# A change to a kernel

A Trainium2 kernel in raw Bass. Each change is traced through the code before it is run; then its result is given, and at the end why.

## The inputs

The reference program's inputs, by name, type and shape:

~~~text
L0_attn_u: float32 [2, 2048, 128]
L0_attn_in_proj_w: float32 [642, 128]
L0_attn_conv_w: float32 [384, 4]
L0_attn_conv_b: float32 [384]
L0_attn_conv_w_bw: float32 [384, 4]
L0_attn_conv_b_bw: float32 [384]
L0_attn_dt_bias: float32 [2]
L0_attn_dt_bias_bw: float32 [2]
L0_attn_A_log: float32 [2]
L0_attn_A_b_log: float32 [2]
L0_attn_D: float32 [2]
L0_attn_D_b: float32 [2]
L0_attn_norm_w: float32 [256]
L0_attn_out_proj_w: float32 [128, 256]
L0_ffn_gate_w: float32 [8, 128]
L0_ffn_gate_b: float32 [8]
L0_ffn_expert_bias: float32 [8]
L0_ffn_w1: float32 [8, 128, 512]
L0_ffn_b1: float32 [8, 512]
L0_ffn_w2: float32 [8, 512, 128]
L0_ffn_b2: float32 [8, 128]
L0_c: float32 [2, 128]
L0_wmod: float32 [128, 768]
~~~

## The kernel

This version passes the check below. Parts that the changes do not touch are left out, as marked.

~~~python
from contextlib import ExitStack
import numpy as np
import concourse.bass as bass
from concourse import mybir
F32 = mybir.dt.float32
BF16 = mybir.dt.bfloat16
ALU = mybir.AluOpType
ACT = mybir.ActivationFunctionType
AX_X = mybir.AxisListType.X
P = 128
B, L, DM = 2, 2048, 128
NH, HD, NS = 2, 128, 64
# ... lines 13 to 17 left out
TPB = L // P
BT = 4
BLK = BT * P
NBLK = TPB // BT
NG = 3
STEPS = 2 * NBLK
CHUNKS = STEPS * BT
# ... lines 25 to 38 left out
NSTEP = B * STEPS
NCH = B * CHUNKS
# ... lines 41 to 43 left out
LAST = NSTEP - 1
# ... lines 45 to 48 left out
def chunk_of(Q):
    b, q = divmod(Q, CHUNKS)
# ... lines 51 to 60 left out
def out_at(S, lag):
    b, s = divmod(S - lag, STEPS)
    if S < lag:
        return None
    if s > NBLK:
        return NBLK * b + s - NBLK - 1
    return NBLK * b - 1 if s == 0 and b >= 1 else None
# ... lines 68 to 70 left out
NORM_AT = {(2, 2): 0, (3, 0): 1, (3, 2): 2, (4, 0): 3}
# ... lines 72 to 74 left out
def side_order():
# ... lines 76 to 87 left out
    yield ("erow", 0)
    for S in range(NSTEP):
        A, A1, g, g1, g2 = proj_at(S), gate_at(S), out_at(S, 0), out_at(S, 1), out_at(S, 2)
        b, s = divmod(S, STEPS)
        nxt = b + 1 if b + 1 < B else None
        for j in range(BT):
            if S == LAST:
                for key in ((("lg", g2),), (("yT", g, 0), ("yT", g, 1), ("rk", g2)), (("o", g), ("h2", g1)),
# ... lines 96 to 101 left out
            if g2 is not None and j == 0:
                yield ("lg", g2)
# ... lines 104 to 108 left out
            if A1 is not None and j == 2:
                yield ("z", A1, 0)
            if g2 is not None and j == 2:
                yield ("rk", g2)
            if g is not None and j == 3:
                yield ("o", g)
            if A1 is not None and j == 3:
                yield ("z", A1, 1)
            if g1 is not None and j == 3:
                yield ("h2", g1)
            if nxt is not None:
                if (s, j) in STEPSIZE_AT:
# ... lines 121 to 129 stand in the diff
                ("rk", last)):
        yield key
USE = {}
for _key in side_order():
    USE[_key] = len(USE)
LATE = 1000
for _bank, _key in enumerate((("yT", B * NBLK - 1, 1), ("o", B * NBLK - 1, 0), ("o", B * NBLK - 1, 1))):
    USE[_key] = LATE + _bank
def build(nc, u, w_xbc, w_zdt, conv_w, conv_b, dt_bias, a_log, d_skip, norm_w, w_out, gate_w, gate_b,
          w1, w2, b2, c_t, wmod, out):
    ctx = ExitStack()
    with ctx:
# ... lines 142 to 145 left out
        bank = [ctx.enter_context(nc.psum_tensor(f"bank{i}", [P, 512], F32)) for i in range(8)]
        NQ = 2 * NH * TPB
        W = NH * TPB
# ... lines 149 to 163 left out
        row = sb("row", [P, B, 4, DM])
# ... lines 165 to 208 left out
        e0rep = sb("e0rep", [P, 2, 3, W])
        er = sb("er", [3 * W, 2 * P])
        esplit = sb("esplit", [3 * W, 2, 2 * P], BF16)
        eparts = sb("eparts", [3 * W, B, 2, P], BF16)
# ... lines 213 to 283 left out
        s_eparts = sem("s_eparts")
# ... lines 285 to 300 left out
        s_ys = sem("s_ys")
# ... lines 302 to 305 left out
        s_yz = sem("s_yz")
# ... lines 307 to 385 left out
        def side(u):
            return bank[u - LATE] if u >= LATE else bank[6 + u % 2]
        def full(u):
            return s_lfull[u - LATE] if u >= LATE else s_full[u % 2]
        def free(u):
            return s_lfree[u - LATE] if u >= LATE else s_free[u % 2]
# ... lines 392 to 397 left out
        def wait_full(eng, u):
            eng.wait_ge(full(u), 1 if u >= LATE else u // 2 + 1)
        def wait_free(eng, u):
            eng.wait_ge(free(u), 1 if u >= LATE else u // 2 + 1)
# ... lines 402 to 415 left out
        def _(sp_):
# ... lines 417 to 437 left out
            sp_.wait_ge(s_tap, HALO * NH * NSTEP)
            sp_.wait_ge(s_tapb, HALO * NSTEP)
            sp_.dma_start(w2s[:, :, :, :], w2).then_inc(s_wf, 16)
            sp_.wait_ge(s_yz, NCH)
# ... lines 442 to 473 left out
        def _(pool):
# ... lines 475 to 510 left out
            for c in range(3):
                pv = pick[c * W:(c + 1) * W, :, :].rearrange("k t (h n) -> k t h n", h=NH)
# ... lines 513 to 553 left out
            def decay_rows(Q):
                b, d, t = chunk_of(Q)
                if Q % CHUNKS == 0:
# ... lines 557 to 564 left out
            def norms(b, d, t0, t1, squares):
                hold(pool, s_sq, squares)
# ... lines 567 to 571 left out
            def forward_norms(g, j0=0, j1=BT):
                b, i = divmod(g, NBLK)
                norms(b, 0, BT * i + j0, BT * i + j1, CHUNKS * b + TPB + BT * i + j1)
            def table_constants():
                hold(pool, s_tap, HALO * NH * NSTEP)
                hold(pool, s_tapb, HALO * NSTEP)
# ... lines 578 to 592 left out
            def second_norm(g):
# ... lines 594 to 600 left out
                pool.tensor_tensor(rows[:, r:r + BT, 0:DM], rows[:, r:r + BT, 0:DM],
                                   row[:, b, 2, :].unsqueeze(1).broadcast_to([P, BT, DM]), ALU.mult).then_inc(s_h2a, 1)
            def shift(g):
                b, r = g // NBLK, (g % RB) * BT
                hold(pool, s_h2a, g + 1)
                pool.tensor_tensor(rows[:, r:r + BT, 0:DM], rows[:, r:r + BT, 0:DM],
                                   row[:, b, 1, :].unsqueeze(1).broadcast_to([P, BT, DM]), ALU.add).then_inc(s_h2, 1)
# ... lines 608 to 615 left out
            def scatter(g):
                hold(pool, s_h2, g + 1)
                if g == LASTG:
                    wait_free(pool, USE["o", g, 0])
                    wait_free(pool, USE["o", g, 1])
                else:
                    wait_free(pool, USE["o", g])
                hold_dma(pool, s_pos, g + 1)
                for j in range(BT):
                    k = (g % RB) * BT + j
                    pool.indirect_dma_start(routed[:, :], bass.IndirectOffsetOnAxis(ap=rowat[:, k, :].bitcast(mybir.dt.uint32), axis=0),
                                            rows[:, k, :], None).then_inc(s_scat[g % RB], 16)
            def cut_b2():
                hold(pool, s_b2in, 16)
                pool.memset(b2one[:, :], 0.0).then_inc(s_b2, 1)
                pool.tensor_copy(b2p[:, :, :], b2r[:, :, :]).then_inc(s_b2, 1)
                hold(pool, s_b2, 2)
                pool.tensor_tensor(b2r[:, :, :], b2r[:, :, :], b2p[:, :, :], ALU.subtract).then_inc(s_b2, 1)
                hold(pool, s_b2, 3)
                pool.tensor_copy(b2p[32:64, :, :], b2r[32:64, :, :]).then_inc(s_b2, 1)
                pool.tensor_copy(b2p[64:96, :, :], b2r[64:96, :, :]).then_inc(s_b2, 1)
                hold(pool, s_b2, 5)
                pool.tensor_tensor(b2r[64:96, :, :], b2r[64:96, :, :], b2p[64:96, :, :], ALU.subtract).then_inc(s_b2, 1)
                hold(pool, s_b2, 6)
                pool.tensor_copy(b2p[64:96, :, :], b2r[64:96, :, :]).then_inc(s_b2, 1)
                for k in range(3):
                    pool.memset(b2one[32 * k:32 * k + 1, :], 1.0).then_inc(s_b2, 1)
                hold(pool, s_b2, 10)
            for Q in range(LA):
                decay_rows(Q)
            raw_bc_there(1)
            taps_bc(1, 2)
            taps_bc(1, 1)
            for Q in range(NCH):
                S, j = divmod(Q, BT)
                b, s = divmod(S, STEPS)
                g, g1, g2 = out_at(S, 0), out_at(S, 1), out_at(S, 2)
                nxt = b + 1 if b + 1 < B else None
                if j == 0 and g is not None:
# ... lines 655 to 662 stand in the diff
                    reciprocal_deviation(NBLK * nxt + RSTD_AT[s, j])
                if j == 1 and g1 is not None:
                    second_deviation(g1)
                    if g1 < TAILG:
                        second_norm(g1)
                if j == 2 and g1 is not None:
                    if g1 < TAILG:
                        shift(g1)
                    numbers(g1)
                if j == 2 and S + 2 < NSTEP:
                    raw_bc_there(S + 2)
# ... lines 674 to 681 stand in the diff
                    if j == 2:
                        forward_norms(LASTG, 0, 2)
                        scatter(g2)
# ... lines 685 to 692 stand in the diff
            numbers(LASTG)
            scatter(LASTG - 1)
            scatter(LASTG)
            def token_numbers(s):
                hold(pool, s_rb[s % RR], 16 * (s // RR + 1))
                if s >= 4:
                    hold(pool, s_out[s % 4], 16 * (s // 4))
                pool.tensor_copy(tok[:, s % 4, :], rr[:, s % RR, 2 * DM:2 * DM + 1]).then_inc(s_tok, 1)
            def put(s):
                hold(pool, s_ob, s + 1)
                hold(pool, s_tok, s + 1)
                pool.indirect_dma_start(out_rows, bass.IndirectOffsetOnAxis(ap=tok[:, s % 4, :].bitcast(mybir.dt.uint32), axis=0),
# ... lines 705 to 713 left out
        def _(act):
            act.wait_ge(s_mod, 32)
            act.activation(csil[:, :], ct_in[:, :], ACT.Silu).then_inc(s_csil, 1)
            def modulate(A):
# ... lines 718 to 723 left out
                act.activation(hT[:, NBLK - 1 - i, :], side(u)[:, :], ACT.Identity, bias=modc[:, 0, b:b + 1],
                               scale=modc[:, 1, b:b + 1]).then_inc(free(u), 1)
            def keep_raw(A, g):
# ... lines 727 to 730 left out
                act.activation(raw[:, g, c0:c0 + BLK], side(u)[:, :], ACT.Copy).then_inc(free(u), 1)
            def tanh_z(A, m):
# ... lines 733 to 737 left out
                act.activation(zt[:, :], side(u)[:, :], ACT.Tanh, scale=0.5).then_inc(s_zt, 1)
            def softplus_exp(b):
                act.wait_ge(s_spe, b * 4 + 1)
                act.activation(sp[:, 2, :], sp[:, 1, :], ACT.Exp, scale=-1.0).then_inc(s_spe, 1)
            def softplus_log(b):
                act.wait_ge(s_spe, b * 4 + 3)
                act.activation(sp[:, 4, :], sp[:, 3, :], ACT.Ln).then_inc(s_spe, 1)
            def decay_tables(b):
                u = USE["pfx", b]
                wait_full(act, u)
                act.activation(etab[:, b, :, :], side(u)[:, 0:2 * NQ].rearrange("p (k c) -> p k c", k=2), ACT.Exp)
# ... lines 749 to 754 stand in the diff
                if S >= 1:
                    act.wait_ge(s_bc, S)
                act.activation(accb[:, :], raw[:, NH, at_raw(b, k):at_raw(b, k) + BLK], ACT.Identity,
                               bias=cb[:, d, NH:NG], scale=cw[:, d, NH, KC - 1:KC]).then_inc(s_tap0b, 1)
            def tap0_x(S, g):
                b, d, k = step_of(S)
                X = NH * S + g
                wait_free(act, USE["raw", NBLK * b + NBLK - 1 - k, g])
                if X >= 1:
                    act.wait_ge(s_gx, X)
                act.activation(bank[1][:, :], raw[:, g, at_raw(b, k):at_raw(b, k) + BLK], ACT.Identity,
# ... lines 766 to 771 left out
            def tanh_x(S, g):
                if S >= 2:
                    act.wait_ge(s_sk, BT * (S - 1))
                act.wait_ge(s_tap, HALO * (NH * S + g + 1))
                act.activation(cx[:, S % 2, g, :], bank[1][:, :], ACT.Tanh).then_inc(s_th, 1)
            def keep_b(S):
                act.wait_ge(s_bc, S + 1)
                if S >= 2:
                    act.wait_ge(s_sg, BT * (S - 1))
                act.activation(bb[0:NS, S % 2, :], cc[0:NS, S % 2, :], ACT.Copy).then_inc(s_bb, 1)
            def c_over_b(S):
                act.wait_ge(s_bb, S + 1)
                act.activation(cc[0:NS, S % 2, :], cc[NS:2 * NS, S % 2, :], ACT.Copy).then_inc(s_cc, 1)
            def tokens_major(Q):
                b, d, t = chunk_of(Q)
                act.wait_ge(s_tx, Q + 1)
                if Q % CHUNKS == 0:
                    act.wait_ge(s_a, b + 1)
                    wait_free(act, USE["pfx", b])
                if Q >= TM:
                    act.wait_ge(s_ys, Q - TM + 1)
                for h in range(NH):
                    act.activation(xt[:, Q % TM, h * HD:(h + 1) * HD], bank[0][:, h * HD:(h + 1) * HD], ACT.Copy,
                                   scale=dtv[:, b, col(d, h, t)])
                for h in range(NH):
                    last = act.activation(bs[:, Q % TM, h, h, :], bank[0][:, DI:DI + NS], ACT.Copy,
                                          scale=etab[:, b, 1, col(d, h, t)])
                last.then_inc(s_xt, 1)
            def decays(Q):
                act.wait_ge(s_sg, Q + 1)
                if Q >= 2:
                    act.wait_ge(s_m, Q - 1)
                act.activation(es[:, Q % 2, :, :], bank[2 + Q % 2][:, 0:DI].rearrange("p (h i) -> p h i", h=NH),
                               ACT.Exp).then_inc(s_e, 1)
# ... lines 806 to 808 left out
            def squares(Q):
                b, d, t = chunk_of(Q)
                act.wait_ge(s_yz, Q + 1)
                if Q >= 1:
                    act.wait_ge(s_sq, Q)
                act.activation(junk[:, :], gated(Q), ACT.Square, accum_out=ssq[:, b, d, t:t + 1]).then_inc(s_sq, 1)
            def forward(g, j0=0, j1=BT):
                b, i = divmod(g, NBLK)
                act.wait_ge(s_rn, b * (NBLK + 1) + i + 2 + j0 // 2)
                for j in range(j0, j1):
                    last = act.activation(yzf[:, g % 2, j, :], yzf[:, g % 2, j, :], ACT.Copy,
                                          scale=rn[:, b, 0, BT * i + j:BT * i + j + 1])
                last.then_inc(s_y1, 1)
            def out_T(g, m):
# ... lines 823 to 826 left out
                act.activation(yT[:, 2 * m:2 * m + 2, :], side(u)[:, :].rearrange("p (j c) -> p j c", j=2),
                               ACT.Copy).then_inc(free(u), 1)
            def second_T(g):
# ... lines 830 to 833 left out
                act.activation(h2c[:, :, :], side(u)[:, :].rearrange("p (j c) -> p j c", j=BT),
                               ACT.Copy).then_inc(free(u), 1)
# ... lines 836 to 850 left out
            act.wait_ge(s_pmod, 2)
            for b in range(B):
                last = act.activation(row[:, b, :, :], bank[2 + b][:, :].rearrange("p (k c) -> p k c", k=4), ACT.Copy)
            last.then_inc(s_row, 1)
            tanh_z(0, 0)
            tanh_z(0, 1)
            tanh_x(0, 0)
            softplus_exp(0)
            softplus_log(0)
            tap0_x(0, 1)
            tanh_bc(0)
# ... lines 862 to 912 stand in the diff
                    keep_raw(A, 0)
# ... lines 914 to 919 stand in the diff
                        out_T(g, 1)
                    if j == 2:
                        forward(LASTG, 0, 2)
                        second_T(g1)
                    continue
                if g is not None and j == 2:
                    out_T(g, 0)
                    out_T(g, 1)
                if A1 is not None and j == 2:
                    tanh_z(A1, 0)
                if A1 is not None and j == 3:
                    tanh_z(A1, 1)
                if g1 is not None and j == 3:
                    second_T(g1)
                if nxt is not None:
                    if (s, j) in MOD_AT:
# ... lines 936 to 944 stand in the diff
            second_T(LASTG - 1)
            second_T(LASTG)
            act.wait_ge(s_nexti, 1)
            act.wait_ge(s_fill0, NFILL0)
            pad_rows(act, ACT_PADS, s_pad_act)
            def rows_T(s):
                act.wait_ge(s_eT, s + 1)
                if s >= 2:
                    act.wait_ge(s_h1, s - 1)
                act.activation(hTs[:, s % 2, :], bank[s % 2][:, 0:P], ACT.Copy).then_inc(s_eTc, 1)
            def rectify_low(s):
# ... lines 956 to 971 left out
        def _(pe):
            def turn(A):
                u = USE["xT", A]
                take(pe, u)
                for j in range(BT):
                    pe.wait_ge(s_xn, BT * A + j + 1)
                    last = pe.transpose(side(u)[:, j * P:(j + 1) * P], xn[:, j, :], ident[:, :])
                last.then_inc(full(u), 1)
            def step_sizes(b):
# ... lines 981 to 984 left out
                for t in range(TPB):
                    last = pe.matmul(side(u)[:, NDT * t:NDT * (t + 1)], hT[:, t // BT, (t % BT) * P:(t % BT + 1) * P],
                                     wz[:, DI:ZW], start=True, stop=True)
                last.then_inc(full(u), 1)
            def some_step_sizes(b, i):
# ... lines 990 to 992 left out
                for j in range(BT):
                    last = pe.matmul(side(u)[:, NDT * j:NDT * (j + 1)], hT[:, NBLK - 1 - i, j * P:(j + 1) * P],
                                     wz[:, DI:ZW], start=True, stop=True)
                last.then_inc(full(u), 1)
            def sums(b):
# ... lines 998 to 1000 left out
                for d in range(2):
                    for k, m in enumerate((incl[:, d, :], strict[:, d, :])):
                        pe.matmul(side(u)[:, k * NQ + d * W:k * NQ + (d + 1) * W], m, av[:, b, d * W:(d + 1) * W],
                                  start=True, stop=True)
                    for h in range(NH):
                        last = pe.matmul(side(u)[h * NS:(h + 1) * NS, 2 * NQ + d * TPB:2 * NQ + (d + 1) * TPB],
                                         ones[:, 0:NS], av[:, b, d * W + h * TPB:d * W + (h + 1) * TPB],
                                         start=True, stop=True)
                last.then_inc(full(u), 1)
            def start_rows(b):
                u = USE["erow", b]
                take(pe, u)
                pe.wait_ge(s_rep, b + 1)
                for d in range(2):
                    last = pe.transpose(side(u)[0:3 * W, d * P:(d + 1) * P], e0rep[:, d].rearrange("p c k -> p (c k)"),
                                        ident[:, :])
                last.then_inc(full(u), 1)
            def project(A, g):
# ... lines 1019 to 1021 left out
                pe.matmul(side(u)[:, :], wx[:, g * P:(g + 1) * P], hT[:, NBLK - 1 - A % NBLK, :],
                          start=True, stop=True).then_inc(full(u), 1)
            def project_z(A, m):
                u = USE["z", A, m]
                take(pe, u)
                for j in range(2):
                    c0 = (2 * m + j) * P
                    last = pe.matmul(side(u)[:, j * DI:(j + 1) * DI], hT[:, NBLK - 1 - A % NBLK, c0:c0 + P], wz[:, 0:DI],
                                     start=True, stop=True)
                last.then_inc(full(u), 1)
            def prepare(Q):
                b, d, t = chunk_of(Q)
                S, j = divmod(Q, BT)
                c0 = (t % BT) * P
                tx, sg = bank[0], bank[2 + Q % 2]
# ... lines 1037 to 1044 stand in the diff
                    pe.transpose(tx[:, h * HD:(h + 1) * HD], cx[:, S % 2, h, c0:c0 + P], ident[:, :])
                pe.transpose(tx[:, DI:DI + P], bb[:, S % 2, c0:c0 + P], ident[:, :]).then_inc(s_tx, 1)
                if Q >= 2:
# ... lines 1048 to 1053 stand in the diff
                pe.wait_ge(s_L, Q + 1)
                for h in range(NH):
                    last = pe.matmul(sg[:, h * P:(h + 1) * P], lseg[:, Q % LA, h, :], incl[:, d, :],
                                     start=False, stop=True, skip_group_check=True)
                last.then_inc(s_sg, 1)
                if Q >= 2:
                    pe.wait_ge(s_S, Q - 1)
                    pe.wait_ge(s_yz, Q - 1)
                for h in range(NH):
                    last = pe.matmul(bank[4 + Q % 2][:, h * HD:(h + 1) * HD], cx[:, S % 2, h, c0:c0 + P],
                                     skip[:, d * NH + h, :], start=(h == 0), stop=False, skip_group_check=True)
                last.then_inc(s_sk, 1)
            def scan(Q):
# ... lines 1067 to 1080 left out
                pe.matmul(ys[:, 0:DI], cs[:, Q % 2, :], st[:, Q % 2, :], start=False, stop=True,
                          skip_group_check=True).then_inc(s_ys, 1)
            def y_turn(g, m):
# ... lines 1084 to 1086 left out
                for j in range(2):
                    for h in range(NH):
                        last = pe.transpose(side(u)[:, j * DI + h * P:j * DI + (h + 1) * P],
                                            yzf[:, g % 2, 2 * m + j, h * P:(h + 1) * P], ident[:, :])
                last.then_inc(full(u), 1)
            def out_proj(g, m=None):
# ... lines 1093 to 1097 left out
                for j in range(BT) if m is None else (2 * m, 2 * m + 1):
                    for h in range(NH):
                        last = pe.matmul(side(u)[:, j * DM:(j + 1) * DM], yT[:, j, h * P:(h + 1) * P],
                                         won[:, g // NBLK, h, :], start=(h == 0), stop=(h == NH - 1))
                last.then_inc(full(u), 1)
            def h2_turn(g):
# ... lines 1104 to 1106 left out
                for j in range(BT):
                    last = pe.transpose(side(u)[:, j * P:(j + 1) * P], rows[:, (g % RB) * BT + j, 0:DM], ident[:, :])
                last.then_inc(full(u), 1)
            def logits(g):
# ... lines 1111 to 1113 left out
                for j in range(BT):
                    last = pe.matmul(side(u)[:, j * NE:(j + 1) * NE], h2c[:, j, :], gw[:, :], start=True, stop=True)
                last.then_inc(full(u), 1)
            def ranks(g):
# ... lines 1118 to 1122 left out
                sums_of = side(u)[:, 0:V].rearrange("p (j e) -> p j e", j=BT)
                pe.matmul(side(u)[:, 0:V], strictb[:, :], hv, start=True, stop=False, skip_group_check=True)
# ... lines 1125 to 1128 left out
                for j in range(BT):
                    last = pe.matmul(side(u)[:, V:V + NE], onesb[:, :], hot[:, g % 2, j, :], start=(j == 0),
# ... lines 1131 to 1160 left out
            for Q in range(NCH):
                S, j = divmod(Q, BT)
                b, s = divmod(S, STEPS)
                A, A1, g, g1, g2 = proj_at(S), gate_at(S), out_at(S, 0), out_at(S, 1), out_at(S, 2)
                nxt = b + 1 if b + 1 < B else None
                if Q + 1 < NCH:
                    prepare(Q + 1)
                scan(Q)
                if S == LAST:
                    if j == 0:
                        logits(g2)
                    if j == 1:
                        y_turn(g, 0)
                        y_turn(g, 1)
                        ranks(g2)
# ... lines 1176 to 1185 left out
                if g2 is not None and j == 0:
                    logits(g2)
# ... lines 1188 to 1193 left out
                    project_z(A1, 0)
                if g2 is not None and j == 2:
                    ranks(g2)
                if g is not None and j == 3:
                    out_proj(g)
                if A1 is not None and j == 3:
                    project_z(A1, 1)
                if g1 is not None and j == 3:
                    h2_turn(g1)
                if nxt is not None:
                    if (s, j) in STEPSIZE_AT:
# ... lines 1205 to 1213 stand in the diff
            y_turn(LASTG, 1)
            out_proj(LASTG, 1)
            h2_turn(LASTG - 1)
            logits(LASTG - 1)
            ranks(LASTG - 1)
            h2_turn(LASTG)
            logits(LASTG)
            ranks(LASTG)
            pe.wait_ge(s_yz, NCH)
            for key in (("o", LASTG, 0), ("o", LASTG, 1), ("h2", LASTG), ("lg", LASTG), ("rk", LASTG)):
                wait_free(pe, USE[key])
# ... lines 1225 to 1271 left out
        def _(dve):
# ... lines 1273 to 1303 left out
            def normed(A):
                b, i = divmod(A, NBLK)
                k = NBLK - 1 - i
                dve.wait_ge(s_rstd, A + 1)
                dve.wait_ge(s_mv, A + 1)
                if A >= 1:
                    wait_full(dve, USE["xT", A - 1])
                for j in range(BT):
                    dve.tensor_scalar(xn[:, j, :], xs[:, b * TPB + k * BT + j, :], mv[:, j, 0:1], rstd[:, j:j + 1],
                                      ALU.subtract, ALU.mult).then_inc(s_xn, 1)
            def gate_z(A, m):
# ... lines 1315 to 1319 left out
                dve.scalar_tensor_tensor(out=zs[:, t0:t0 + 2, :].rearrange("p t c -> p (t c)"), in0=zt[:, :],
                                         scalar=1.0, in1=side(u)[:, :], op0=ALU.add,
                                         op1=ALU.mult).then_inc(free(u), 1)
# ... lines 1323 to 1328 left out
            def softplus_arg(b):
                u = USE["dt", b]
                wait_full(dve, u)
                dt_cols = side(u)[:, 0:NDT * TPB].rearrange("p (t h) -> p h t", h=NH)
                for d in range(2):
                    last = dve.tensor_tensor(sp[:, 0, d * W:(d + 1) * W].rearrange("p (h t) -> p h t", h=NH),
                                             dt_cols, biasb[:, d * NH:(d + 1) * NH, :], ALU.add)
                last.then_inc(free(u), 1)
                wait_free(dve, u)
                softplus_size(b)
            def some_softplus_arg(b, i):
# ... lines 1340 to 1342 left out
                dt_cols = side(u)[:, 0:NDT * BT].rearrange("p (t h) -> p h t", h=NH)
                for d in range(2):
                    last = dve.tensor_tensor(sp[:, 0, d * W:(d + 1) * W].rearrange("p (h t) -> p h t", h=NH)[:, :, t0:t0 + BT],
                                             dt_cols, biasb[:, d * NH:(d + 1) * NH, t0:t0 + BT], ALU.add)
                last.then_inc(free(u), 1)
# ... lines 1348 to 1352 left out
            def softplus_one(b):
                dve.wait_ge(s_spe, b * 4 + 2)
                dve.tensor_scalar(sp[:, 3, :], sp[:, 2, :], 1.0, None, ALU.add).then_inc(s_spe, 1)
# ... lines 1356 to 1366 left out
                link(dve.tensor_tensor(dtv[:, b, :], sp[:, 4, :], sp[:, 0, :], ALU.add))
                dve.tensor_tensor(av[:, b, :], dtv[:, b, :], ab[:, :, :].rearrange("p k t -> p (k t)"),
                                  ALU.mult).then_inc(s_a, 1)
            def decay_copies(b):
                wait_free(dve, USE["pfx", b])
                for c in range(3):
                    last = dve.tensor_copy(e0rep[:, :, c, :], etab[:, b, 0, :].rearrange("p (d k) -> p d k", d=2))
                last.then_inc(s_rep, 1)
            nsp = [0]
            def split(ins):
                nsp[0] += 1
# ... lines 1378 to 1389 stand in the diff
                dve.tensor_copy(ep[W:2 * W, :], esplit[W:2 * W, 1, :])
                split(dve.tensor_tensor(er[:, :], er[:, :], esplit[:, 1, :], ALU.subtract))
                dve.tensor_copy(ep[2 * W:3 * W, :], er[2 * W:3 * W, :]).then_inc(s_eparts, 1)
            def tap_x(S, g, k):
                b, d, blk = step_of(S)
                X = NH * S + g
                c0 = at_raw(b, blk) + (k - HALO) * (1 - 2 * d)
                if k == HALO - 1:
                    dve.wait_ge(s_tap0, X + 1)
                else:
                    dve.wait_ge(s_tap, HALO * X + HALO - 1 - k)
# ... lines 1401 to 1416 left out
            def mix(Q):
# ... lines 1418 to 1421 left out
                if Q >= 2:
                    dve.wait_ge(s_ys, Q - 1)
# ... lines 1424 to 1429 left out
            def carry(Q):
                b, d, t = chunk_of(Q)
                dve.wait_ge(s_ys, Q + 1)
# ... lines 1433 to 1439 left out
            def gate_y(Q):
                b, d, t = chunk_of(Q)
                S, j = divmod(Q, BT)
                if d == 1 and b >= 1 and j == 0 and S % STEPS == 1:
                    dve.wait_ge(s_ysum, 2 * NBLK * b)
                if d == 0 and j == 0:
                    g = NBLK * b + S % STEPS - NBLK
                    if g >= 2:
                        wait_free(dve, USE["yT", g - 2, 0])
                        wait_free(dve, USE["yT", g - 2, 1])
                if d == 1 and j == 0:
# ... lines 1451 to 1456 stand in the diff
                b, i = divmod(g, NBLK)
                dve.wait_ge(s_y1, g + 1 + j0 // 2)
                for j in range(j0, j1):
                    t = BT * i + j
                    last = dve.scalar_tensor_tensor(out=yzf[:, g % 2, j, :], in0=yzb[:, at_yzb(b, t), :],
                                                    scalar=rn[:, b, 1, t:t + 1], in1=yzf[:, g % 2, j, :],
                                                    op0=ALU.mult, op1=ALU.add)
                    if j % 2 == 1:
                        last.then_inc(s_ysum, 1)
            def residual(g, m=None):
                a, r = g % 2, (g % RB) * BT
# ... lines 1468 to 1472 left out
                dve.tensor_tensor(rows[:, r + j0:r + j1, DM:2 * DM],
                                  side(u)[:, j0 * DM:j1 * DM].rearrange("p (j c) -> p j c", c=DM),
                                  xs[:, BT * g + j0:BT * g + j1, :], ALU.add).then_inc(free(u), 1)
# ... lines 1476 to 1487 left out
            def second_norm(g):
# ... lines 1489 to 1496 left out
                dve.tensor_tensor(rows[:, r:r + BT, 0:DM], rows[:, r:r + BT, 0:DM],
                                  row[:, b, 2, :].unsqueeze(1).broadcast_to([P, BT, DM]), ALU.mult).then_inc(s_h2a, 1)
                dve.wait_ge(s_h2a, g + 1)
                dve.tensor_tensor(rows[:, r:r + BT, 0:DM], rows[:, r:r + BT, 0:DM],
                                  row[:, b, 1, :].unsqueeze(1).broadcast_to([P, BT, DM]), ALU.add).then_inc(s_h2, 1)
# ... lines 1502 to 1505 left out
            def choose(g):
# ... lines 1507 to 1512 left out
                dve.tensor_tensor(lg[:, :, :], side(u)[:, 0:BT * NE].rearrange("p (j e) -> p j e", j=BT),
                                  gb_sum[:, :].unsqueeze(1).broadcast_to(wide), ALU.add).then_inc(free(u), 1)
# ... lines 1515 to 1523 left out
            def place(g):
# ... lines 1525 to 1529 left out
                rank = side(u)[:, 0:V].rearrange("p (j e) -> p j e", j=BT)
                step(g, dve.tensor_tensor(nextrow[:, 1 - a, :], side(u)[:, V:V + NE], nextrow[:, a, :], ALU.add), 5)
                dve.tensor_tensor(pos[:, :, :], rank, nextrow[:, a, :].unsqueeze(1).broadcast_to([P, BT, NE]),
                                  ALU.add).then_inc(free(u), 1)
                wait_free(dve, u)
                step(g, dve.tensor_tensor(pos[:, :, :], pos[:, :, :], hot[:, a, :, :], ALU.mult), 6)
                step(g, dve.tensor_reduce(posf[:, :], pos[:, :, :], AX_X, ALU.add), 7)
                if g >= RB:
                    dve.wait_ge(s_scat[g % RB], 64 * (g // RB))
                dve.tensor_copy(rowat[:, r:r + BT, :].rearrange("p j c -> p (j c)"), posf[:, :]).then_inc(s_pos, 1)
            def gates_of_rows():
                dve.wait_ge(s_row, 1)
                dve.tensor_copy(onesb[:, :], ones[:, :])
# ... lines 1543 to 1555 stand in the diff
                for b in range(B):
                    last = dve.scalar_tensor_tensor(out=row[:, b, 0:4:3, :], in0=row[:, b, 0:4:3, :], scalar=-1.0,
                                                    in1=gtmp[:, b], op0=ALU.add, op1=ALU.mult)
                link(last)
                for b in range(B):
                    last = dve.tensor_tensor(won[:, b], won[:, b],
                                             row[:, b, 0, :].unsqueeze(1).broadcast_to([P, NH, DM]), ALU.mult)
                last.then_inc(s_gate, 1)
            stats(0)
            dve.wait_ge(s_pmod, 1)
            dve.tensor_copy(modc[:, 0, :], bank[0][:, 0:B])
            dve.tensor_scalar(modc[:, 1, :], bank[0][:, B:2 * B], 1.0, None, ALU.add).then_inc(s_modc, 1)
            normed(0)
            stats(1)
            normed(1)
# ... lines 1571 to 1574 left out
            normed(2)
# ... lines 1576 to 1579 left out
            normed(3)
# ... lines 1581 to 1590 left out
            gate_x(0, 0)
            softplus_one(0)
            softplus_end(0)
            taps_x(0, 1)
            gate_bc(0)
            gate_x(0, 1)
            decay_copies(0)
            dve.tensor_tensor(gb_sum[:, :], gbias[:, 0, :], gbias[:, 1, :], ALU.add)
            for k in range(2 * NH):
                dve.tensor_scalar(skip[:, k, :], ident[:, :], dsk[:, k:k + 1], None, ALU.mult)
            dve.memset(padrow[:, :], 0.0).then_inc(s_dve, 1)
            cnt[0] += 1
# ... lines 1603 to 1608 stand in the diff
            last.then_inc(s_scaled, 1)
            mix(0)
            def conv_a(S, j):
                if S == 0:
                    if j == 0:
                        tap_x(1, 0, 2)
                    else:
                        gate_x(*((1, 0), (1, 1), (2, 0))[j - 1])
                elif j < 2:
                    if S + 1 < NSTEP:
                        if j == 0:
                            tap_x(S + 1, 1, 2)
                        else:
                            gate_x(S + 1, 1)
                elif S + 2 < NSTEP:
                    if j == 2:
                        tap_x(S + 2, 0, 2)
                    else:
                        gate_x(S + 2, 0)
            def conv_b(S, j):
# ... lines 1629 to 1631 left out
                elif S == 0 and j in (1, 2):
                    taps_x(j, 2 - j)
                elif j == 0 and S + 1 < NSTEP:
                    tap_x(S + 1, 1, 1)
                    tap_x(S + 1, 1, 0)
                elif j == 2 and S + 2 < NSTEP:
                    tap_x(S + 2, 0, 1)
                    tap_x(S + 2, 0, 0)
                if j == 1 and S + 1 < NSTEP:
                    gate_bc(S + 1)
            for Q in range(NCH):
                S, j = divmod(Q, BT)
# ... lines 1644 to 1657 stand in the diff
                    dve.memset(rows[:, :, 2 * DM:], 0.0).then_inc(s_tail, 1)
                if S == STEPS and j == 2:
                    p0 = at_raw(1, 0)
                    dve.memset(raw[:, :, p0 - HALO:p0], 0.0).then_inc(s_halo, 1)
                if S == LAST:
                    if j == 0:
                        choose(g2)
                        both(g)
                    if j == 1:
                        place(g2)
                        second_norm(g1)
                    if j == 2:
# ... lines 1670 to 1672 left out
                        choose(g1)
                    continue
                if g2 is not None and j == 0:
                    choose(g2)
                if g is not None and j == 1:
                    both(g)
                if A1 is not None and j == 2:
                    gate_z(A1, 0)
                if g2 is not None and j == 2:
                    place(g2)
                if g is not None and j == 3:
                    residual(g)
# ... lines 1685 to 1706 stand in the diff
            residual(LASTG, 0)
            residual(LASTG, 1)
            choose(LASTG - 1)
            second_norm(LASTG)
            place(LASTG - 1)
            choose(LASTG)
            place(LASTG)
            nt = [0]
            NTAB0 = 3
            def tab(ins):
                nt[0] += 1
                ins.then_inc(s_tab, 1)
                dve.wait_ge(s_tab, NTAB0 + nt[0])
            dve.wait_ge(s_tapb, HALO * NSTEP)
# ... lines 1721 to 1739 left out
            dve.tensor_tensor(gdiff, row[:, 1, 3, :], row[:, 0, 3, :], ALU.subtract).then_inc(s_gd, 1)
# ... lines 1741 to 1750 left out
            def gates(s):
# ... lines 1752 to 1756 left out
                dve.scalar_tensor_tensor(out=gsel[:, a, :], in0=gdiff, scalar=flag[:, a, :],
                                         in1=row[:, 0, 3, :], op0=ALU.mult, op1=ALU.add).then_inc(s_gs, 1)
# ... lines 1759 to 1813 left out
~~~

## The check

Each version is built for the chip and then run in the instruction-level simulator with its race detector on. The run must end, and the outputs must be finite and agree with the reference within bounds. A version can fail by a data race, a semaphore race, a deadlock, NaN or inf, wrong values, a read of memory that it has not written, or a refusal by the build. The simulator fills memory that was never written with NaN and refuses most reads of bytes that still belong to an earlier tile.

## Change 1, to the kernel above

~~~diff
--- before.py
+++ after.py
@@ -121,9 +121,9 @@
                     yield ("dt", nxt, STEPSIZE_AT[s, j])
                 if (s, j) in TURN_AT:
                     yield ("xT", NBLK * nxt + TURN_AT[s, j])
-                if (s, j) == (6, 1):
+                if (s, j) == (6, 0):
                     yield ("pfx", nxt)
-                if (s, j) == (7, 0):
+                if (s, j) == (6, 3):
                     yield ("erow", nxt)
     last = B * NBLK - 1
     for key in (("rk", last - 2), ("h2", last - 1), ("lg", last - 1), ("rk", last - 1), ("h2", last), ("lg", last),
@@ -655,8 +655,12 @@
                     forward_norms(g)
                 if Q + LA < NCH:
                     decay_rows(Q + LA)
+                if S == 0 and j == 2:
+                    cut_b2()
                 if j == 0 and S + 1 < NSTEP:
                     taps_bc(S + 1, 0)
+                if j == 0 and out_at(S, 3) is not None and S <= LAST:
+                    scatter(out_at(S, 3))
                 if s == NBLK and j == 1:
                     norms(b, 1, 0, TPB, CHUNKS * b + TPB)
                 if nxt is not None and (s, j) in RSTD_AT:
@@ -674,8 +678,6 @@
                     taps_bc(S + 2, 2)
                 if j == 3 and S + 2 < NSTEP:
                     taps_bc(S + 2, 1)
-                if j == 3 and g2 is not None and S < LAST:
-                    scatter(g2)
                 if S == LAST:
                     if j == 0:
                         table_constants()
@@ -685,8 +687,6 @@
                     if j == 3:
                         second_deviation(g)
                         numbers(g)
-                if S == 1 and j == 2:
-                    cut_b2()
             forward_norms(LASTG, 2, BT)
             scatter(LASTG - 2)
             second_deviation(LASTG)
@@ -749,6 +749,10 @@
                 act.activation(etot[:, b, :, :],
                                side(u)[:, 2 * NQ:2 * NQ + 2 * TPB].rearrange("p (d t) -> p d t", d=2),
                                ACT.Exp).then_inc(free(u), 1)
+            def start_rows_out(b):
+                u = USE["erow", b]
+                wait_full(act, u)
+                act.activation(er[:, :], side(u)[0:3 * W, 0:2 * P], ACT.Copy).then_inc(free(u), 1)
             def tap0_bc(S):
                 b, d, k = step_of(S)
                 wait_free(act, USE["raw", NBLK * b + NBLK - 1 - k, 2])
@@ -862,51 +866,66 @@
             tanh_x(0, 1)
             decay_tables(0)
             keep_b(0)
+            start_rows_out(0)
             c_over_b(0)
             tap0_bc(1)
             tap0_x(1, 0)
             tokens_major(0)
             decays(0)
             def conv_first(S, j):
+                if j == 3:
+                    squares(BT * S + 3)
                 if S == 0 and j == 1:
                     tanh_x(1, 0)
+                    squares(0)
                     tanh_bc(1)
                     tap0_x(1, 1)
                 elif S == 0 and j == 2:
                     tanh_x(1, 1)
-                    keep_b(1)
                     tap0_bc(2)
                     c_over_b(1)
                     tap0_x(2, 0)
                 elif j == 1:
                     if S + 1 < NSTEP:
                         tanh_x(S + 1, 1)
+                    squares(BT * S)
+                    if S + 1 < NSTEP:
                         tanh_bc(S + 1)
                     if S + 2 < NSTEP:
                         tap0_x(S + 2, 0)
                 elif j == 2:
                     if S + 1 < NSTEP:
-                        keep_b(S + 1)
+                        c_over_b(S + 1)
                     if S + 2 < NSTEP:
                         tap0_bc(S + 2)
-                    if S + 1 < NSTEP:
-                        c_over_b(S + 1)
                 elif j == 3 and S + 2 < NSTEP:
-                    tanh_x(S + 2, 0)
                     tap0_x(S + 2, 1)
             for Q in range(NCH):
                 S, j = divmod(Q, BT)
                 b, s = divmod(S, STEPS)
                 A, A1, g, g1 = proj_at(S), gate_at(S), out_at(S, 0), out_at(S, 1)
                 nxt = b + 1 if b + 1 < B else None
-                if Q >= 1:
+                if S == LAST and j == 2 or j == 3:
                     squares(Q - 1)
-                if Q + 1 < NCH:
+                if j == 3 and S + 2 < NSTEP:
+                    tokens_major(Q + 1)
+                    tanh_x(S + 2, 0)
+                    decays(Q + 1)
+                elif j % 2 == 1 and Q + 1 < NCH:
                     tokens_major(Q + 1)
                     decays(Q + 1)
+                elif j % 2 == 0:
+                    decays(Q + 1)
+                    if j == 2 and S + 1 < NSTEP:
+                        keep_b(S + 1)
+                    tokens_major(Q + 1)
                 conv_first(S, j)
-                if nxt is not None and (s, j) == (6, 2):
+                if nxt is not None and (s, j) == (5, 3):
+                    softplus_log(nxt)
+                if nxt is not None and (s, j) == (6, 1):
                     decay_tables(nxt)
+                if nxt is not None and (s, j) == (7, 0):
+                    start_rows_out(nxt)
                 if g is not None and j == 0:
                     forward(g)
                 if A is not None and j == 0:
@@ -914,6 +933,8 @@
                     keep_raw(A, 1)
                 if A is not None and j == 1:
                     keep_raw(A, 2)
+                if j == 1 and S < LAST:
+                    squares(Q)
                 if S == LAST:
                     if j == 1:
                         out_T(g, 0)
@@ -936,9 +957,6 @@
                         modulate(NBLK * nxt + MOD_AT[s, j])
                     if (s, j) == (5, 1):
                         softplus_exp(nxt)
-                    if (s, j) == (5, 3):
-                        softplus_log(nxt)
-            squares(NCH - 1)
             out_T(LASTG, 0)
             forward(LASTG, 2, BT)
             out_T(LASTG, 1)
@@ -1037,8 +1055,6 @@
                 if j == 0:
                     pe.wait_ge(s_gx, NH * (S + 1))
                     pe.wait_ge(s_cc, S + 1)
-                if Q % CHUNKS == 0:
-                    pe.wait_ge(s_eparts, b + 1)
                 if Q >= 1:
                     pe.wait_ge(s_xt, Q)
                 for h in range(NH):
@@ -1048,6 +1064,8 @@
                     pe.wait_ge(s_m, Q - 1)
                 pe.matmul(sg[:, DI:DI + P], bb[:, S % 2, c0:c0 + P], cc[:, S % 2, c0:c0 + P],
                           start=True, stop=True)
+                if Q % CHUNKS == 0:
+                    pe.wait_ge(s_eparts, b + 1)
                 pe.matmul(sg[:, DI + P:DI + 2 * P], pick[:, t, :], eparts[:, b, d, :], start=True, stop=True)
                 pe.matmul(sg[:, 0:DI], identb[:, :], negm[:, d, :, :].rearrange("p h i -> p (h i)"),
                           start=True, stop=False, skip_group_check=True)
@@ -1205,9 +1223,9 @@
                         some_step_sizes(nxt, STEPSIZE_AT[s, j])
                     if (s, j) in TURN_AT:
                         turn(NBLK * nxt + TURN_AT[s, j])
-                    if (s, j) == (6, 1):
+                    if (s, j) == (6, 0):
                         sums(nxt)
-                    if (s, j) == (7, 0):
+                    if (s, j) == (6, 3):
                         start_rows(nxt)
             ranks(LASTG - 2)
             out_proj(LASTG, 0)
@@ -1378,12 +1396,10 @@
                 ins.then_inc(s_split, 1)
                 dve.wait_ge(s_split, nsp[0])
             def cut_starts(b):
-                u = USE["erow", b]
-                wait_full(dve, u)
-                dve.tensor_copy(er[:, :], side(u)[0:3 * W, 0:2 * P]).then_inc(free(u), 1)
-                wait_free(dve, u)
+                wait_free(dve, USE["erow", b])
                 split(dve.tensor_copy(esplit[:, 0, :], er[:, :]))
                 split(dve.tensor_tensor(er[:, :], er[:, :], esplit[:, 0, :], ALU.subtract))
+            def cut_rest(b):
                 split(dve.tensor_copy(esplit[:, 1, :], er[:, :]))
                 ep = eparts[:, b].rearrange("p d c -> p (d c)")
                 dve.tensor_copy(ep[0:W, :], esplit[0:W, 0, :])
@@ -1451,6 +1467,7 @@
                     A = NBLK * b + S % STEPS
                     wait_free(dve, USE["z", A, 0])
                     wait_free(dve, USE["z", A, 1])
+                dve.wait_ge(s_ys, Q + 1)
                 dst = yzb[:, at_yzb(b, t), :] if d else yzf[:, S % 2, t % BT, :]
                 dve.tensor_tensor(dst, bank[4 + Q % 2][:, 0:DI], zs[:, at_zs(b, t), :], ALU.mult).then_inc(s_yz, 1)
             def both(g, j0=0, j1=BT):
@@ -1543,13 +1560,13 @@
                 dve.tensor_copy(strictb[:, :], strict[:, 1, :])
                 for b in range(B):
                     dve.tensor_scalar(row[:, b, 2, :], row[:, b, 2, :], 1.0, None, ALU.add)
-                g2 = row[:, :, 0:4:3, :]
                 link(dve.tensor_scalar(gtmp[:, 0], row[:, 0, 0:4:3, :], -1.0, None, ALU.mult))
                 link(dve.tensor_scalar(gtmp[:, 1], row[:, 1, 0:4:3, :], -1.0, None, ALU.mult))
                 for b in range(B):
                     last = dve.tensor_tensor(gtmp[:, b], gtmp[:, b], row[:, b, 0:4:3, :], ALU.max)
                 link(last)
                 link(dve.tensor_scalar(gtmp[:, :, :, :], gtmp[:, :, :, :], 0.25, None, ALU.max))
+            def signs_of_rows():
                 for b in range(B):
                     last = dve.tensor_scalar(row[:, b, 0:4:3, :], row[:, b, 0:4:3, :], 0.0, 2.0, ALU.is_ge, ALU.mult)
                 link(last)
@@ -1603,6 +1620,7 @@
             dve.wait_ge(s_dve, cnt[0])
             fill0(dve.memset(padrow[:, 2 * DM:2 * DM + 1], float(NTOK)))
             cut_starts(0)
+            cut_rest(0)
             for h in range(NH):
                 for b in range(B):
                     last = dve.tensor_scalar(won[:, b, h, :], wo[:, h, :], nw[:, h:h + 1], 0.5, ALU.mult, ALU.mult)
@@ -1644,14 +1662,27 @@
                 b, s = divmod(S, STEPS)
                 A1, g, g1, g2 = gate_at(S), out_at(S, 0), out_at(S, 1), out_at(S, 2)
                 nxt = b + 1 if b + 1 < B else None
+                if nxt is not None and (s, j) in NORM_AT:
+                    normed(NBLK * nxt + NORM_AT[s, j])
+                if nxt is not None and (s, j) == (5, 2):
+                    softplus_one(nxt)
+                gate_y(Q)
+                if j == 3:
+                    conv_a(S, j)
                 if Q + 1 < NCH:
                     mix(Q + 1)
-                conv_a(S, j)
+                if j < 3:
+                    conv_a(S, j)
                 carry(Q)
-                gate_y(Q)
+                if nxt is not None and (s, j) == (7, 0):
+                    cut_starts(nxt)
+                if nxt is not None and (s, j) == (7, 1):
+                    cut_rest(nxt)
                 conv_b(S, j)
-                if S == 4 and j == 1:
+                if S == 1 and j == 1:
                     gates_of_rows()
+                if S == 1 and j == 3:
+                    signs_of_rows()
                 if S == 4 and j == 3:
                     dve.wait_ge(s_b2, 10)
                     dve.wait_ge(s_gate, 1)
@@ -1685,22 +1716,16 @@
                 if A1 is not None and j == 3:
                     gate_z(A1, 1)
                 if nxt is not None:
-                    if (s, j) in NORM_AT:
-                        normed(NBLK * nxt + NORM_AT[s, j])
                     if (s, j) in STAT_AT:
                         stats(NBLK * nxt + STAT_AT[s, j])
                     if (s, j) in ARG_AT:
                         some_softplus_arg(nxt, ARG_AT[s, j])
                     if (s, j) == (5, 0):
                         softplus_size(nxt)
-                    if (s, j) == (5, 2):
-                        softplus_one(nxt)
-                    if (s, j) == (6, 0):
+                    if (s, j) == (5, 3):
                         softplus_end(nxt)
-                    if (s, j) == (6, 3):
+                    if (s, j) == (6, 2):
                         decay_copies(nxt)
-                    if (s, j) == (7, 1):
-                        cut_starts(nxt)
             place(LASTG - 2)
             both(LASTG, 2, BT)
             second_norm(LASTG - 1)
~~~

### Trace

1. The hunks, in order.
- `side_order`: `pfx` moves from (6,1) to (6,0), `erow` from (7,0) to (6,3). Banks 6/7, `s_full`, `s_free`.
- Pool: `cut_b2` moves from S=1 to S=0, j=2. `scatter(g2)` at j=3 becomes `scatter(out_at(S, 3))` at j=0.
- ACT: new `start_rows_out` (PSUM side bank to `er`). `squares`, `decays`, `tokens_major`, `keep_b`, `tanh_x(S + 2, 0)`, `softplus_log` and `decay_tables` are reordered.
- PE: the `s_eparts` wait moves lower in `prepare`; `sums` and `start_rows` move to match the first hunk.
- DVE: `cut_starts` loses its PSUM copy and is split off from `cut_rest`; `gate_y` gains an `s_ys` wait and runs before `mix(Q + 1)`; `normed`, `softplus_one`, `softplus_end`, `decay_copies` and the row gates move.

2. Constants: TPB=16, NBLK=4, STEPS=8, CHUNKS=32, NSTEP=16, NCH=64, LAST=15. `out_at(S,0)` gives 0,1,2,3 at S=5..8 and 4,5,6 at S=13..15; LASTG=7.

3. Side order. Does PE still take the banks in key order? PE calls `sums(nxt)` at (6,0) and `start_rows(nxt)` at (6,3), both after the step-size and turn calls, as the generator yields them. The lines for raw and yT are left out but unchanged. The order agrees.

4. Scatter. Is a group lost or scattered twice? The old rule gave groups 0..3 at S=7..10; S=15 was excluded and group 4 had its own call at LAST, j=2. The new rule gives 0..3 at S=8..11; `out_at(12)` has s=4 and gives None at S=15. The calls for 4, 5, 6 and 7 remain. Each group occurs once, in order. `place(g)` is at S=g+7, so `s_pos` is met from an earlier step. Could a rows-ring waiter on DVE cycle with the later scatter? Before scatter 0 at S=8, Pool needs `forward_norms(3)`, thus `squares(31)`, thus `gate_y(31)`, which DVE issues before `residual(2)` at S=7, j=3. Nothing printed makes a cycle, though RB and the `residual` wait are left out.

5. `cut_b2`. Its first hold is `s_b2in`, a DMA whose issue lines are left out. The sequence inside is unchanged, and its printed DVE consumer waits `s_b2, 10` at S=4. Nothing printed makes it depend on Pool at S=0, j=2 or later.

6. `squares` order. Each waits `s_sq >= Q`, so one out of order on ACT hangs. S=0: `squares(0)` in `conv_first` at j=1, then `squares(1)` at the end of j=1, then `squares(2)` and `squares(3)` at j=3. A middle S=7: 28, 29 at j=1; 30, 31 at j=3. S=15: 60 at j=1; the tail call is barred by `S < LAST`; 61 at j=2; 62 and 63 at j=3. All 64 run once, in order. Pool's `forward_norms(LASTG, 0, 2)` at LAST, j=2 needs 32+16+12+2=62 squares, and index 61 is issued on ACT before `forward(LASTG, 0, 2)`. It closes.

7. Do the early squares block ACT against DVE? `squares(Q)` needs `gate_y(Q)`, which needs `scan(Q)`. PE runs `prepare(Q+1)` first, needing `s_xt >= Q+1`, from `tokens_major(Q)` one ACT iteration earlier, and `s_S`, `s_yz >= Q`, from DVE iteration Q-1. `scan(Q)` uses `mix(Q)`, issued at DVE iteration Q-1. No link returns to the blocked ACT instruction.

8. ACT at even j: `decays(Q+1)` precedes `tokens_major(Q+1)`. `decays` needs `s_sg >= Q+2`, at the end of the score matmuls in `prepare(Q+1)`, which needs only `s_xt >= Q+1`. No cycle; Q+1 is at most 63 because j is even. At Q=63 neither branch issues past the end.

9. ACT at j=2: `keep_b(S+1)` now stands before `tokens_major`. It needs `s_bc >= S+2`, from `gate_bc(S+1)` in `conv_b(S,1)`, which follows `tanh_bc(S+1)` at ACT j=1. Its `s_sg >= 4S` covers the last readers of that `bb` slot, up to `prepare(4S-1)`. `c_over_b(S+1)` follows, and `prepare(4S+4)` asks for `s_cc` only in PE iteration 4S+3.

10. ACT at j=3: `tanh_x(S+2,0)` waits `s_sk >= 4S+4`, from `prepare(4S+3)`, so the `cx` slot has no PE reader left in `prepare`. Its last taps come from `conv_b(S,2)`. DVE then does `gate_x(S+2,0)` before `mix(Q+1)`; ACT does `tanh_x` before `decays(Q+1)`. The two orders match. `tap0_x(S+2,1)` after `squares(Q)` needs that same `gate_x`, already issued.

11. `gate_y` before `carry`. Earlier the read of `bank[4 + Q % 2]` came after `carry`'s `s_ys` wait. The new `dve.wait_ge(s_ys, Q + 1)` supplies it. The bank's next writer is `prepare(Q+2)`, which waits `s_yz >= Q+1`. Neither a race nor a bank collision; the Trainium skill's PSUM page asks for a semaphore guard per bank and quadrant, and this is one.

12. `er` now has two engines. At the start: PE `start_rows(0)` raises full, ACT copies `[0:96, 0:256]` to `er` and raises free, DVE `cut_starts` waits that free. The operand is fp32 PSUM, which ScalarE may read. For batch 1, ACT overwrites `er` that `cut_rest(0)` read: is that ordered? `cut_rest(0)` ends in `s_eparts`; PE waits it in `prepare(0)`, later issues `start_rows(1)`, and ACT waits that full. A chain covers it.

13. Start-up cycle? `start_rows_out(0)` sits before `c_over_b(0)`. It needs `decay_copies(0)` on DVE, which needs `decay_tables(0)`, earlier on ACT, and `gate_bc(0)`, `gate_x(0,1)`, whose tanh calls are earlier too. `prepare(0)` waits both `s_cc` and `s_eparts`; the old version had `s_eparts` first, so `start_rows(0)` must already precede it. Closed.

14. Batch 1 chain. `softplus_exp` at ACT (5,1), `softplus_one` at the start of DVE (5,2), `softplus_log` at ACT (5,3), `softplus_end` at the end of DVE (5,3): `s_spe` 6, 7, 8 in turn. `sums` at PE (6,0), `decay_tables` at ACT (6,1), `decay_copies` at DVE (6,2), `start_rows` at PE (6,3), `start_rows_out` at ACT (7,0), `cut_starts` at DVE (7,0), `cut_rest` at (7,1). `prepare(32)` runs in PE iteration 31, at (7,3). Writes to `etab`, `dtv`, `av` and `eparts` go to index b=1. At (6,3) the erow bank needs an earlier side use freed by DVE or ACT in that step or before; neither waits on erow there.

15. The moved `s_eparts` wait still precedes the `pick`/`eparts` matmul, the only printed PE reader. The transposes above it do not touch `eparts`.

16. `normed` at the start of an iteration needs `s_rstd` and the previous turn. `normed(5)` at (3,0) precedes `gate_y(12)`, but Pool and PE at (3,0) need only DVE work up to iteration 11 on the printed waits, since `scan(12)` rests on `mix(12)` and `carry(11)`. `STAT_AT` calls came after `normed` before as well.

17. Row gates. `gates_of_rows` waits `s_row`, set before the ACT loop. `signs_of_rows` two chunks later starts after the linked maximum, so `gtmp` is complete; `row` is overwritten only after its reads. The removed local `g2` has no printed reader. `s_gate` is raised at S=1, ahead of the wait at S=4. Whether `gtmp` shares bytes with an early buffer is left out.

18. No fault stands in the printed lines. The riskiest new access is ACT's write of `er` for batch 1, closed by the wait on `s_eparts` in `prepare(0)` followed by the full of `start_rows(1)`; next is `gate_y`'s early PSUM read, closed by its new `s_ys` wait. Remaining doubt lies in the unseen `s_b2in` DMA, the ring RB and `gtmp`. A pass is forecast.

Verdict before the run: it passes the check (chance of passing: 79 in 100).

### Result

The version passed the check.

## Why change 1 passed

A near version failed with a data race:

~~~text
PsumBankConflict: PSUM bank conflict (core 0): DVE READ(bank4) and the earlier PE WRITE(bank4) both use PSUM bank 4, partitions 0-31, and nothing orders them: the earlier instruction is PE instruction #78 and engine DVE is only synchronized with PE instructions through #64.
Prior Instruction I-4201 :  PE Matmult out=[dt.float32@bank4_set+384:[[512, 128], [1, 128]]] in=[dt.float32@xt_set+128:[[512, 128], [1, 128]], dt.float32@bs_set+128:[[512, 128], [1, 128]]] start_tensor_calc=False stop_tensor_calc=False tile_size=(128, 128) tile_position=(0, 0) 
[cut]
~~~

From that version to this one:

~~~diff
--- before.py
+++ after.py
@@ -1468,4 +1468,5 @@
                     wait_free(dve, USE["z", A, 0])
                     wait_free(dve, USE["z", A, 1])
+                dve.wait_ge(s_ys, Q + 1)
                 dst = yzb[:, at_yzb(b, t), :] if d else yzf[:, S % 2, t % BT, :]
                 dve.tensor_tensor(dst, bank[4 + Q % 2][:, 0:DI], zs[:, at_zs(b, t), :], ALU.mult).then_inc(s_yz, 1)
~~~

The place most easily broken is the PSUM read in `gate_y`. Change 1 issues `gate_y(Q)` ahead of `mix(Q + 1)` and `carry(Q)`. In the passing kernel before it, `carry(Q)` ran first on DVE, and its `dve.wait_ge(s_ys, Q + 1)` protected the read of `bank[4 + Q % 2]`. The added `dve.wait_ge(s_ys, Q + 1)` in `gate_y` restores that order. `s_ys` is raised by the last matmul of `scan(Q)`; the Trainium skill's TensorE page says matmuls complete in program order, so that count also covers the scan's earlier writes.

The near version lacks only this line. Its message names a DVE read of bank4 against PE matmul #78, which writes `bank4_set+384` from `xt_set` and `bs_set`, while DVE is synchronized with PE only through #64. The bytes need not overlap: `gate_y` reads columns `0:DI` and the matmul writes from column 384. The deciding rule, in the message and on the skill's PSUM page, is per bank and 32-partition quadrant.

In the other direction `prepare(Q + 2)` waits `s_yz >= Q + 1` before it starts the bank again. The moved `er` copy is ordered by `wait_free(dve, USE["erow", b])`, and for batch 1 by `s_eparts` in `prepare(0)`.

On a chip. No chip run of this version is shown, and a pass in the simulator leaves that open.

The trace in hindsight. The forecast was right. Step 11 decided it: it found the lost order and the new `s_ys` wait, though step 18 ranked `er` above it.

Step 4 is false in "`place(g)` is at S=g+7": that holds for groups 0 to 3, while `place(4)` runs at S=15. Step 8 is false in "needs only `s_xt >= Q+1`": before `s_sg` rises, `prepare(Q+1)` also waits `s_L >= Q+2` and, from Q=1, `s_m >= Q`. Step 13 is false in "the old version had `s_eparts` first": the removed wait stood after `pe.wait_ge(s_cc, S + 1)`. The old `prepare(0)` still waited for `s_eparts`, so its conclusion that `start_rows(0)` comes earlier holds.

Steps 7, 13 and 16 rested partly on left-out lines of `scan` and the start-up. For the simulator, the pass settles the doubts about `s_b2in`, RB and `gtmp`.

To carry over. When a PSUM read moves ahead of another instruction group on its engine, check whether that group's wait was what ordered the read, and count every writer of the bank, including those on other columns.
